# A change to a kernel

A Trainium2 kernel in raw Bass. Each change is traced through the code before it is run; then its result is given, and at the end why.

## The inputs

From the reference program:

~~~python
kernel_name = 'mk_gnn_ffn_d1_gnn_r8_fc1e0b'
~~~

The reference program's inputs, by name, type and shape:

~~~text
x: float32 [12500, 256]
src: int32 [200000]
dst: int32 [200000]
edge_weight: float32 [200000]
L0_gnn_c1_w1: float32 [256, 256]
L0_gnn_c1_b1: float32 [256]
L0_gnn_c1_w2: float32 [256, 256]
L0_gnn_c1_b2: float32 [256]
L0_gnn_c1_g: float32 [256]
L0_gnn_c1_b: float32 [256]
L0_gnn_bn1_g: float32 [256]
L0_gnn_bn1_b: float32 [256]
L0_gnn_c2_w1: float32 [256, 256]
L0_gnn_c2_b1: float32 [256]
L0_gnn_c2_w2: float32 [256, 256]
L0_gnn_c2_b2: float32 [256]
L0_gnn_c2_g: float32 [256]
L0_gnn_c2_b: float32 [256]
L0_gnn_bn2_g: float32 [256]
L0_gnn_bn2_b: float32 [256]
L0_ffn_Wr: float32 [256, 8]
L0_ffn_br: float32 [8]
L0_ffn_W1: float32 [8, 256, 256]
L0_ffn_b1: float32 [8, 256]
L0_ffn_g1: float32 [8, 256]
L0_ffn_be1: float32 [8, 256]
L0_ffn_m1: float32 [8, 256]
L0_ffn_v1: float32 [8, 256]
L0_ffn_W2: float32 [8, 256, 256]
L0_ffn_b2: float32 [8, 256]
L0_ffn_g2: float32 [8, 256]
L0_ffn_be2: float32 [8, 256]
L0_ffn_m2: float32 [8, 256]
L0_ffn_v2: float32 [8, 256]
L0_ffn_Wo: float32 [8, 256, 256]
L0_ffn_bo: float32 [8, 256]
~~~

## The kernel

This version passes the check below. Parts that the changes do not touch are left out, as marked.

~~~python
def build(nc, a, out):
    import math
    import concourse.bass as bass
    from concourse import mybir
    from contextlib import ExitStack
    fp32, f32r, i32 = mybir.dt.float32, mybir.dt.float32r, mybir.dt.int32
    ALU, ACT, AX = mybir.AluOpType, mybir.ActivationFunctionType, mybir.AxisListType
    P = 128
    N, C = a["x"].shape
    E = a["src"].shape[0]
    NX = a["L0_ffn_Wr"].shape[1]
    KC = C // P
    TPC = 4
    CH = TPC * P
    NCH = -(-N // CH)
    ET = -(-E // P)
    GT = 4
    GE = GT * P
    NG = -(-E // GE)
    GB = -(-NG // P)
    GW = GB * P
    TW = NG + NG % 2
    NB = -(-N // P)
# ... lines 24 to 29 left out
    USED = [[3, 2, 1, 0], [3, 2, 1, 0, 4]]
    RUNS = [(m, n, w, win) for w, runs in SHEETS for m, n, win in runs]
    SEGS, SHEET = [], []
# ... lines 33 to 40 left out
    SHEET_S = [sum(count for count, w in SHEET[:i]) for i in range(len(SHEET) + 1)]
    FGL = [SEG_G[SHEET_S[len(used)]] for used in USED]
    FG = FGL[1]
    FB = -(-FG // P)
    FR = [min(P, FG - b * P) for b in range(FB)]
    seg_of = [k for k, (n, w, win) in enumerate(SEGS) for _ in range(n)]
    SLOPE, FLOOR = 5, 15
# ... lines 48 to 73 left out
    def sem(name):
        return top.enter_context(nc.semaphore(name))
# ... lines 76 to 97 left out
    ZERO_Q = [q + 5 for q in HOT_Q]
# ... lines 99 to 113 left out
    with top:
        ident = sb(top, "ident", [P, P])
# ... lines 116 to 118 left out
        ones_row = sb(top, "ones_row", [1, P])
# ... lines 120 to 150 left out
        src_col = sb(edges, "src_col", [P, GT * TW], i32)
        rel_col = sb(edges, "rel_col", [P, GT * TW])
        ew_col = sb(edges, "ew_col", [P, GT * TW])
        base_row = sb(edges, "base_row", [1, GW], i32)
        lane = sb(edges, "lane", [P, P])
        far = sb(edges, "far", [1, 1], i32)
        seg_i = sb(edges, "seg_i", [1, len(SEGS)], i32)
        key_col = sb(edges, "key_col", [P, GT * FG])
        low_col = sb(edges, "low_col", [P, GT * FG])
# ... lines 160 to 165 left out
        def first_layer():
            with ExitStack() as s:
# ... lines 168 to 171 left out
                raw = {"src": in_agg(0, i32), "dst": in_agg(1, i32), "ew": in_agg(2)}
                src_f, dst_f = in_agg(3), in_agg(4)
                col_row, rel_row, past_row, key_row, high_row, low_row = (
                    agg[:, 1, i * FB * GE:(i + 1) * FB * GE].rearrange("p (b e) -> p b e", e=GE) for i in range(6))
                high_i = agg[:, 1, 6 * FB * GE:7 * FB * GE].bitcast(i32).rearrange("p (b e) -> p b e", e=GE)
# ... lines 177 to 180 left out
                past_c = sb(s, "past_c", [P, FB])
# ... lines 182 to 185 left out
                seg_row = sb(s, "seg_row", [1, FB * P])
                last_row, win_row = sb(s, "last_row", [1, FB * P]), sb(s, "win_row", [1, FB * P])
                seg_c, shift_c = sb(s, "seg_c", [P, 3 * FB]), sb(s, "shift_c", [P, FB])
                tile_min, window_f = sb(s, "tile_min", [P, FB * GT]), sb(s, "window_f", [P, FB * GT])
                window_i = sb(s, "window_i", [P, FB * GT], i32)
                group_min = sb(s, "group_min", [P, GB])
                group_max = sb(s, "group_max", [P, GB])
                span = sb(s, "span", [P, 1])
                limit = sb(s, "limit", [P, GB])
                base_i = sb(s, "base_i", [GB, P], i32)
                prow = [sb(s, f"prow{i}", [P, P]) for i in range(3)]
                brow = sb(s, "brow", [1, 2 * C])
                X = [sb(s, f"a_x{i}", [P, TPC, C]) for i in range(3)]
# ... lines 199 to 202 left out
                pT = [ps(s, f"a_pt{i}", [P, KC * CH]) for i in range(2)]
# ... lines 204 to 206 left out
                cent_a, cent_v = sem("a_cent_a"), sem("a_cent_v")
                turned, evac = sem("a_turned"), sem("a_evac")
                init, clear = sem("init"), sem("clear")
# ... lines 210 to 233 stand in the diff
                bounds = [(ready[c] + 1, (c + 1) * CH) for c in range(FRONT_C[0], NCH - 1) if ready[c] + 1 < NG]
                least_of_groups = [(FGL[0], bounds[0][0], 0)] + [
                    (lo, hi, node) for (lo, node), (hi, _) in zip(bounds, bounds[1:] + [(NG, N)]) if hi > lo]
                full_blocks, last_groups, last_edges = NG // P, E // GE - (NG // P) * P, E % GE
                n_index = 1 + bool(last_groups) + bool(last_edges)
                with nc.Block() as block:
                    @block.sync
                    def _(g):
                        def load(c):
# ... lines 243 to 245 left out
                            for j, k, r, d in rows(a["x"], c):
                                g.dma_start(X[c % 3][0:r, j:j + k, :], d).then_inc(rows_in[c % 3], 16)
# ... lines 248 to 261 left out
                    def _(g):
                        g.memset(ident[:, :], 0.0).then_inc(init, 1)
                        g.wait_ge(init, 1)
                        g.affine_select(out=ident[:, :], in_=ident[:, :], compare_op=ALU.not_equal, fill=1.0, base=0,
                                        pattern=[[-1, P]], channel_multiplier=1).then_inc(init, 1)
                        g.memset(eps_ln[:, :], LN_EPS).then_inc(init, 1)
                        g.memset(eps_ffn[:, :], FFN_EPS).then_inc(init, 1)
                        g.memset(wr_raw[:, :, :], 0.0).then_inc(init, 1)
                        g.memset(br_col[:, :], 0.0).then_inc(init, 1)
                        g.memset(ones_row[:, :], 1.0).then_inc(init, 1)
                        g.iota(lane[:, :], pattern=[[1, P]], base=0, channel_multiplier=0,
                               allow_small_or_imprecise_dtypes=True).then_inc(init, 1)
                        g.memset(one_col[:, :], 1.0).then_inc(init, 1)
                        g.memset(zero_col[:, :], 0.0).then_inc(init, 1)
# ... lines 276 to 284 left out
                        ins.then_inc(init, 1)
# ... lines 286 to 292 left out
                        g.wait_ge(clear, 3)
                        for n, dram, landed in (("src", a["src"], src_in), ("dst", a["dst"], dst_in),
                                                ("ew", a["edge_weight"], ew_in)):
                            lo = full_blocks * P * GE
                            g.dma_start(raw[n][:, 0:full_blocks, :],
                                        dram[0:lo].rearrange("(b p e) -> p b e", p=P, e=GE)).then_inc(landed, 16)
                            if last_groups:
                                g.dma_start(raw[n][0:last_groups, GB - 1, :],
                                            dram[lo:lo + last_groups * GE].rearrange("(p e) -> p e", e=GE)).then_inc(landed, 16)
                            if last_edges:
                                lo += last_groups * GE
                                g.dma_start(raw[n][last_groups:last_groups + 1, GB - 1, 0:last_edges],
                                            dram[lo:E].rearrange("(p e) -> p e", p=1)).then_inc(landed, 16)
                                if n == "dst":
                                    need = GE - last_edges
                                    g.dma_start(raw[n][last_groups:last_groups + 1, GB - 1, last_edges:GE],
                                                dram[E - need:E].rearrange("(p e) -> p e", p=1)).then_inc(landed, 16)
                        g.wait_ge(init, 6)
                        g.dma_start(bo_sb[:, :], a["L0_ffn_bo"]).then_inc(par_in, 16)
                        g.dma_start(br_col[0:NX, :], a["L0_ffn_br"].rearrange("(p n) -> p n", n=1)).then_inc(par_in, 16)
                        g.dma_start(wr_raw[:, :, 0:NX], a["L0_ffn_Wr"].rearrange("(k p) n -> p k n", p=P)).then_inc(par_in, 16)
                        for i, n in enumerate(conv_names):
                            g.dma_start(prow[2][KC * i:KC * (i + 1), :],
                                        a[n].rearrange("(m p) -> m p", p=P)).then_inc(par_in, 16)
                        for layer in range(2):
                            for i, n in enumerate(("g", "b", "be", "m", "v")):
# ... lines 319 to 324 stand in the diff
                        g.dma_start(w1[:, :, :], conv_weight("w1", 0)).then_inc(w1_in, 16)
                        for l in range(2):
                            g.dma_start(brow[0:1, l * C:(l + 1) * C],
                                        a[f"L0_gnn_c{l + 1}_b1"].rearrange("(p n) -> p n", p=1)).then_inc(bias_in, 16)
                        g.wait_ge(init, 4)
                        for i in range(NCH + 4):
                            c = i - 2
                            if 0 <= c < NCH:
                                g.wait_ge(turned, c + 1)
                                if c >= 2:
                                    g.wait_ge(prod, c - 1)
                                nn = nodes(c)
# ... lines 337 to 342 stand in the diff
                                if c >= 2:
                                    g.wait_ge(turned, c - 1)
                                for j, r in tiles(c)[0:TPC - 1]:
                                    ins = g.activation(Y[c % 2][0:r, j, :], X[c % 3][0:r, j, :], ACT.Identity,
# ... lines 347 to 356 left out
                            if c < NCH:
                                g.wait_ge(aggr, c + 1)
                                for j, k, r in groups(c):
                                    v = mv_of(c)[0:r, j:j + k, 1]
# ... lines 361 to 367 stand in the diff
                                g.wait_ge(idx, SEG)
# ... lines 369 to 392 stand in the diff
                            g.memset(raw[n][:, GB - 1, :], 0).then_inc(clear, 1)
                        for i in range(NCH + 4):
                            c = i - 1
                            if 0 <= c < NCH:
                                if c >= 2:
                                    g.wait_ge(turned, c - 1)
                                if len(tiles(c)) == TPC:
                                    j, r = tiles(c)[TPC - 1]
                                    g.tensor_scalar(Y[c % 2][0:r, j, :], X[c % 3][0:r, j, :], mv_of(c)[0:r, j, 0:1], None,
                                                    ALU.subtract).then_inc(cent_v, 1)
# ... lines 403 to 408 left out
                            if 0 <= c < NCH:
# ... lines 410 to 415 left out
                                for j, r in tiles(c):
                                    ins = g.scalar_tensor_tensor(
                                        H[c % 3][0:r, j, :], pH[c % 2][0:r, j, :], mv_of(c)[0:r, j, 1:2], b1_all[0][0:r, :],
                                        ALU.mult, ALU.add)
                                ins.then_inc(biased, 1)
                            c = i
                            if c < NCH:
                                g.wait_ge(rows_in[c % 3], dma_value(c, 3))
                                for j, r in tiles(c):
                                    ins = g.bn_stats(ST[c % 2][0:r, j, :], X[c % 3][0:r, j, :])
# ... lines 426 to 431 left out
                                for j, k, r in groups(c):
                                    ins = g.tensor_scalar(mv_of(c)[0:r, j:j + k, 2], mv_of(c)[0:r, j:j + k, 0], -1.0, None, ALU.mult)
                                ins.then_inc(minus, 1)
                            if i == 1:
                                flat = pH[1][:, :, :].rearrange("p j n -> p (j n)")
                                g.wait_ge(side_p, BIASES)
                                for l in range(2):
# ... lines 439 to 468 stand in the diff
                                                    flat[0:1, SEG_G[k]:SEG_G[k + m]].rearrange("o (m n) -> o m n", n=n), AX.X, ALU.min)
                                if FG < FB * P:
                                    g.tensor_copy(seg_row[:, FG:FB * P], flat[0:1, FG:FB * P])
                                g.tensor_copy(base_f[:, :], flat[0:GB, 0:P]).then_inc(idx, 1)
                                g.wait_ge(idx, GMIN)
                                for (m, n, w, win), k in zip(RUNS, RUN_S):
                                    g.tensor_copy(seg_row[:, SEG_G[k]:SEG_G[k + m]].rearrange("o (m n) -> o m n", n=n),
                                                  seg_min[:, k:k + m].unsqueeze(2).broadcast_to([1, m, n]))
                                g.tensor_copy(base_i[:, :], base_f[:, :])
# ... lines 478 to 530 stand in the diff
                                for layer in range(2):
                                    ins = g.tensor_reduce(least[:, 1 + layer:2 + layer], seg_min[:, 0:SHEET_S[len(USED[layer])]], AX.X, ALU.max)
                                ins.then_inc(late, 1)
                                g.wait_ge(late, 2)
                                g.tensor_tensor(under_row, least_row, base_r, ALU.subtract)
                                g.tensor_tensor(over_row, base_r, most_row, ALU.subtract)
                                for layer in range(2):
                                    v = least[:, 1 + layer:2 + layer]
                                    ins = g.tensor_scalar(v, v, float(W_SEG - FRONT_C[layer] * CH), None, ALU.add)
                                ins.then_inc(late, 1)
                                g.wait_ge(late, 3)
                                g.tensor_reduce(least[:, 0:1], under_row, AX.X, ALU.max)
                                g.tensor_reduce(least[:, 3:4], over_row, AX.X, ALU.max).then_inc(late, 1)
                                g.wait_ge(late, 4)
                                g.tensor_reduce(least[:, 4:5], least[:, 0:4], AX.X, ALU.max).then_inc(late, 1)
# ... lines 546 to 563 stand in the diff
                        g.wait_ge(base_ld, 16)
                        g.wait_ge(window_st, 16 * FB)
                        g.memset(base_i[0:1, 0:1], 0)
                    @block.tensor
                    def _(g):
                        g.wait_ge(init, 2)
                        for i in range(NCH + 4):
                            c = i - 2
                            if 0 <= c < NCH:
# ... lines 573 to 575 left out
                                if c >= 2:
                                    g.wait_ge(evac, c - 1)
                                if c + 1 == I_REL:
                                    g.wait_ge(idx, GMIN)
# ... lines 580 to 586 stand in the diff
                                    g.wait_ge(par_v, 1)
                                for j, r in tiles(c):
                                    for k in range(KC):
# ... lines 590 to 595 stand in the diff
                                if c == 0:
                                    g.wait_ge(w1_in, 16)
                                if c == 1:
# ... lines 599 to 606 left out
                            if i == 1:
                                flat = pH[1][:, :, :].rearrange("p j n -> p (j n)")
                                g.wait_ge(init, 7)
                                g.wait_ge(bias_in, 32)
# ... lines 611 to 662 stand in the diff
        F0 = [f * GT for f in FGL]
        NTL = [ET - f for f in F0]
        NQL = [NG - f for f in FGL]
# ... lines 666 to 672 left out
        far_sem = {n: sem(f"far_{n}") for n in ("idx", "gathered", "landed", "onehot", "sums", "added", "fixed", "split",
                                                "whole", "turned", "kept", "stored")}
# ... lines 675 to 691 left out
        def hot(layer, t):
            f, j = HOT_G[layer][t // GT], t % GT
            n, w, win = SEGS[seg_of[f]]
# ... lines 695 to 753 left out
        for layer in range(2):
            at = []
            for k in ADD_SEQ[layer]:
                i, j = SEG_AT[k]
                last = unit_at[layer][NB * (USED[layer].index(i) + 1) - 1]
# ... lines 759 to 766 left out
        for layer in range(2):
# ... lines 768 to 770 left out
            at, last = [], ZERO_Q[layer] + 3 - gap
            for c in seq:
                last = max(free[c], last + gap if last + gap < n_q - 4 else last)
# ... lines 774 to 789 left out
        def aggregate(layer):
            with ExitStack() as s:
# ... lines 792 to 840 left out
                def turns(g, start=None, window=None, tile=None, after=None, chunk=None):
# ... lines 842 to 857 left out
                with nc.Block() as block:
                    @block.sync
                    def _(g):
                        if layer == 0:
                            g.wait_ge(window_st, 16 * FB)
# ... lines 863 to 866 left out
                        def load(a):
# ... lines 868 to 870 left out
                            if hg == 0 and i in MADE[layer]:
                                last = made.index(SHEET_S[i + 1] - 1)
# ... lines 873 to 894 left out
                    def _(g):
                        def gather(t):
# ... lines 897 to 900 left out
                            g.indirect_dma_start(G[t % R], None, h_dram[layer], bass.IndirectOffsetOnAxis(
                                ap=src_col[:, col:col + 1], axis=0)).then_inc(ga[t % R], 16)
# ... lines 903 to 907 left out
                        def tile(q, j):
                            g.tensor_copy(far_idx[:, :], src_col[:, bass.ds(q + j * TW, 1)]).then_inc(far_sem["idx"], 1)
# ... lines 910 to 921 left out
                    def _(g):
                        def hot_products(t):
                            f, j, m, w, win = hot(layer, t)
# ... lines 925 to 1006 left out
                    def _(g):
                        def clear(m, part=0, parts=1):
# ... lines 1009 to 1046 left out
                        if layer == 0:
                            for k in range(KC):
                                g.activation(agg[:, k, 0:UPPER[0]], zero_col[:, :].broadcast_to([P, UPPER[0]]), ACT.Copy).then_inc(agg_set, 1)
# ... lines 1050 to 1110 left out
                    def _(g):
# ... lines 1112 to 1121 left out
                        def hot_rows(t):
                            f, j, m, w, win = hot(layer, t)
# ... lines 1124 to 1130 left out
                        def hot_add(t):
                            f, j, m, w, win = hot(layer, t)
# ... lines 1133 to 1150 left out
                        def seg_add(n):
# ... lines 1152 to 1159 left out
                            win = agg[:, :, bass.ds(base, w)]
# ... lines 1161 to 1201 left out
                        for q in range(NQ):
# ... lines 1203 to 1209 left out
                            win = agg[:, :, bass.ds(base, wide)]
# ... lines 1211 to 1249 left out
                        def tile(q, j):
# ... lines 1251 to 1256 left out
                            win = agg[:, :, bass.ds(base, P)]
# ... lines 1258 to 1968 left out
        def sb_right(name, shape, dt=fp32):
            return top.enter_context(nc.sbuf_tensor(name, shape, dt, side="right"))
# ... lines 1971 to 1997 left out
~~~

## The check

Each version is built for the chip and then run in the instruction-level simulator with its race detector on. The run must end, and the outputs must be finite and agree with the reference within bounds. A version can fail by a data race, a semaphore race, a deadlock, NaN or inf, wrong values, a read of memory that it has not written, or a refusal by the build. The simulator fills memory that was never written with NaN and refuses most reads of bytes that still belong to an earlier tile.

## Change 1, to the kernel above

~~~diff
--- before.py
+++ after.py
@@ -210,24 +210,22 @@
                 w1_in, bias_in, par_in = sem("w1_in"), sem("bias_in"), sem("par_in")
                 src_in, dst_in, ew_in = sem("src_in"), sem("dst_in"), sem("ew_in")
                 spread_v = sem("spread_v")
-                idx = sem("idx")
+                idx, edge, spans = sem("idx"), sem("edge"), sem("spans")
                 side_p = sem("side_p")
-                BIASES, MINS, SEG_COLS, SPANS, TURNS = 1, 2, 3, 4, 4
+                BIASES, MINS, SEG_COLS, TURNS = 1, 2, 3, 3
                 turn_a, par_v = sem("turn_a"), sem("par_v")
                 base_st, base_ld = sem("base_st"), sem("base_ld")
                 late = sem("late")
-                SRC, DST, MIN, MAX, HIGH_I, HIGH, LOW = range(1, 8)
-                REL = LOW + GB
-                GMIN = REL + 2
-                (SEG, SEGC, SHIFT, COL, WINDOW, WINDOW_I, TILE_REL, PAST, KEY_IN, PAST_C, KEY, WIDE, FAR_MAX, WIDE_MAX,
-                 SPAN) = range(GMIN + 1, GMIN + 16)
-                SPAN_ALL, FAR = SPAN + 1, SPAN + 3
+                (SRC, DST, HIGH, HIGH_N, LOW, REL, SHIFT, COL, WINDOW, WINDOW_I, TILE_REL, KEY_HIGH, PAST, KEY_IN, KEY) = range(1, 16)
+                MIN, TILE_MIN, MAX, HIGH_I, GMIN, SEG, SEGC, GMAX, PAST_C, WIDE, FAR_MAX, WIDE_MAX = range(1, 13)
+                SPAN, SPAN_ALL, FAR = 1, 2, 4
                 per = (KC * CH) // GE
                 turns = [(what, list(range(lo, min(lo + per, GB))))
                          for lo in range(0, GB, per) for what in ("src", "ew", "dst")] + [("front", [b]) for b in range(FB)]
                 NT = len(turns)
-                I_INDEX, I_REL, I_SEG, I_BASE, I_TURN = 5, 6, 7, 8, 9
-                I_PAR = I_TURN + NT
+                I_INDEX, I_REL, I_SEG, I_TURN = 5, 6, 7, 8
+                I_BASE, I_PAR = I_TURN + NT, I_TURN + NT + 1
+                SPANS = TURNS + NT + 1
                 assert I_PAR < NCH
                 def mv_of(c):
                     return ln1[:, c * TPC:(c + 1) * TPC, :]
@@ -319,6 +317,44 @@
                                 w = NX * KC
                                 g.dma_start(prow[layer][w * i:w * (i + 1), :],
                                             a[f"L0_ffn_{n}{layer + 1}"].rearrange("e (m p) -> (e m) p", p=P)).then_inc(par_in, 16)
+                        low, last, win = (seg_c[:, n * FB:(n + 1) * FB] for n in range(3))
+                        by_tile = [v.rearrange("p b (j e) -> p (b j) e", e=P) for v in (rel_row, col_row)]
+                        g.wait_ge(src_in, 16 * n_index)
+                        g.tensor_copy(src_f[:, :, :], raw["src"][:, :, :]).then_inc(edge, 1)
+                        g.wait_ge(dst_in, 16 * (n_index + bool(last_edges)))
+                        g.tensor_copy(dst_f[:, :, :], raw["dst"][:, :, :]).then_inc(edge, 1)
+                        g.wait_ge(idx, HIGH_I)
+                        g.tensor_copy(high_row, high_i).then_inc(edge, 1)
+                        g.wait_ge(edge, HIGH)
+                        g.tensor_scalar(low_row, high_row, float(P), None, ALU.mult).then_inc(edge, 1)
+                        g.wait_ge(edge, HIGH_N)
+                        g.tensor_tensor(low_row, low_row, src_f[:, 0:FB, :], ALU.subtract).then_inc(edge, 1)
+                        g.wait_ge(idx, MAX)
+                        g.tensor_tensor(dst_f[:, :, :], dst_f[:, :, :], group_min[:, :].unsqueeze(2).broadcast_to([P, GB, GE]),
+                                        ALU.subtract).then_inc(edge, 1)
+                        g.wait_ge(idx, SEGC)
+                        g.tensor_tensor(shift_c[:, :], group_min[:, 0:FB], low, ALU.subtract).then_inc(edge, 1)
+                        g.wait_ge(edge, SHIFT)
+                        g.tensor_tensor(col_row[:, :, :], dst_f[:, 0:FB, :], shift_c[:, :].unsqueeze(2).broadcast_to([P, FB, GE]),
+                                        ALU.add).then_inc(edge, 1)
+                        for b in range(FB):
+                            ins = g.tensor_scalar(window_f[:, b * GT:(b + 1) * GT], tile_min[:, b * GT:(b + 1) * GT],
+                                                  low[:, b:b + 1], last[:, b:b + 1], ALU.subtract, ALU.min)
+                        ins.then_inc(edge, 1)
+                        g.wait_ge(edge, WINDOW)
+                        g.tensor_copy(window_i[:, :], window_f[:, :]).then_inc(edge, 1)
+                        g.tensor_tensor(by_tile[0], by_tile[1], window_f[:, :].unsqueeze(2).broadcast_to([P, FB * GT, P]),
+                                        ALU.subtract).then_inc(edge, 1)
+                        for b in range(FB):
+                            ins = g.tensor_scalar(key_row[:, b, :], high_row[:, b, :], win[:, b:b + 1], None, ALU.mult)
+                        ins.then_inc(edge, 1)
+                        g.wait_ge(edge, KEY_HIGH)
+                        for b in range(FB):
+                            ins = g.tensor_scalar(past_row[:, b, :], rel_row[:, b, :], win[:, b:b + 1], -65536.0, ALU.is_ge, ALU.mult)
+                        ins.then_inc(edge, 1)
+                        g.tensor_tensor(key_row, key_row, rel_row[:, :, :], ALU.add).then_inc(edge, 1)
+                        g.wait_ge(edge, KEY_IN)
+                        g.tensor_tensor(key_row, key_row, past_row, ALU.add).then_inc(edge, 1)
                     N_PAR = 3 + len(conv_names) + 10
                     @block.scalar
                     def _(g):
@@ -337,6 +373,24 @@
                                 g.activation(YT[c % 2][:, :, 0:nn],
                                              pT[c % 2][:, :].rearrange("p (k n) -> p k n", k=KC)[:, :, 0:nn],
                                              ACT.Copy).then_inc(evac, 1)
+                            if I_TURN <= i < I_TURN + NT:
+                                what, bs = turns[i - I_TURN]
+                                dstbuf = {"src": src_col, "ew": ew_col, "dst": rel_col, "front": None}[what]
+                                g.wait_ge(side_p, TURNS + i - I_TURN + 1)
+                                if what == "front":
+                                    b, r = bs[0], FR[bs[0]]
+                                    for n, x in enumerate((key_col, low_col)):
+                                        ins = g.activation(
+                                            x[:, :].rearrange("p (j f) -> p j f", f=FG)[:, :, b * P:b * P + r],
+                                            pT[(i - 1) % 2][:, n * GE:(n + 1) * GE].rearrange("p (j f) -> p j f", f=P)[:, :, 0:r],
+                                            ACT.Copy)
+                                    bs = []
+                                for n, gb in enumerate(bs):
+                                    ins = g.activation(
+                                        dstbuf[:, :].rearrange("p (j q) -> p j q", q=TW)[:, :, gb * P:min((gb + 1) * P, TW)],
+                                        pT[(i - 1) % 2][:, n * GE:(n + 1) * GE].rearrange("p (j q) -> p j q", q=P)[
+                                            :, :, 0:min(P, TW - gb * P)], ACT.Copy)
+                                ins.then_inc(turn_a, 1)
                             c = i - 1
                             if 0 <= c < NCH:
                                 g.wait_ge(minus, c + 1)
@@ -361,7 +415,7 @@
                                     ins = g.activation(v, v, ACT.Sqrt, bias=eps_ln[0:r, :])
                                 ins.then_inc(sd, 1)
                             if i == I_BASE:
-                                g.wait_ge(idx, WINDOW_I)
+                                g.wait_ge(edge, WINDOW_I)
                                 for b, r in enumerate(FR):
                                     g.dma_start(window_dram[b * P:b * P + r, :], window_i[0:r, b * GT:(b + 1) * GT]).then_inc(window_st, 16)
                             if i == I_SEG:
@@ -369,24 +423,6 @@
                                 g.dma_start(base_dram, base_i[:, :]).then_inc(base_st, 16)
                                 g.wait_ge(base_st, 16)
                                 g.dma_start(base_row[:, :], base_dram.rearrange("(o b) p -> o (b p)", o=1)).then_inc(base_ld, 16)
-                            if I_TURN <= i < I_TURN + NT:
-                                what, bs = turns[i - I_TURN]
-                                dstbuf = {"src": src_col, "ew": ew_col, "dst": rel_col, "front": None}[what]
-                                g.wait_ge(side_p, TURNS + i - I_TURN + 1)
-                                if what == "front":
-                                    b, r = bs[0], FR[bs[0]]
-                                    for n, x in enumerate((key_col, low_col)):
-                                        ins = g.activation(
-                                            x[:, :].rearrange("p (j f) -> p j f", f=FG)[:, :, b * P:b * P + r],
-                                            pT[(i - 1) % 2][:, n * GE:(n + 1) * GE].rearrange("p (j f) -> p j f", f=P)[:, :, 0:r],
-                                            ACT.Copy)
-                                    bs = []
-                                for n, gb in enumerate(bs):
-                                    ins = g.activation(
-                                        dstbuf[:, :].rearrange("p (j q) -> p j q", q=TW)[:, :, gb * P:min((gb + 1) * P, TW)],
-                                        pT[(i - 1) % 2][:, n * GE:(n + 1) * GE].rearrange("p (j q) -> p j q", q=P)[
-                                            :, :, 0:min(P, TW - gb * P)], ACT.Copy)
-                                ins.then_inc(turn_a, 1)
                     @block.vector
                     def _(g):
                         for n in ("src", "dst", "ew"):
@@ -439,30 +475,34 @@
                                     ins = g.tensor_copy(b1_all[l][:, :], flat[:, l * C:(l + 1) * C])
                                 ins.then_inc(spread_v, 1)
                             if i == I_INDEX:
-                                g.wait_ge(clear, 3)
-                                g.wait_ge(src_in, 16 * n_index)
-                                g.tensor_copy(src_f[:, :, :], raw["src"][:, :, :]).then_inc(idx, 1)
-                                g.wait_ge(dst_in, 16 * (n_index + bool(last_edges)))
-                                g.tensor_copy(dst_f[:, :, :], raw["dst"][:, :, :]).then_inc(idx, 1)
-                                g.wait_ge(idx, DST)
+                                g.wait_ge(edge, DST)
                                 g.tensor_reduce(group_min[:, :], dst_f[:, :, :], AX.X, ALU.min).then_inc(idx, 1)
-                                g.tensor_reduce(group_max[:, :], dst_f[:, :, :], AX.X, ALU.max)
                                 g.tensor_reduce(tile_min[:, :], dst_f[:, 0:FB, :].rearrange("p b (j e) -> p (b j) e", e=P), AX.X,
                                                 ALU.min).then_inc(idx, 1)
+                                g.tensor_reduce(group_max[:, :], dst_f[:, :, :], AX.X, ALU.max).then_inc(idx, 1)
                                 g.tensor_single_scalar(high_i, raw["src"][:, 0:FB, :], P.bit_length() - 1,
                                                        ALU.arith_shift_right).then_inc(idx, 1)
-                                g.wait_ge(idx, HIGH_I)
-                                g.tensor_copy(high_row, high_i).then_inc(idx, 1)
-                                g.wait_ge(idx, HIGH)
-                                g.scalar_tensor_tensor(low_row, high_row, float(P), src_f[:, 0:FB, :], ALU.mult,
-                                                       ALU.subtract).then_inc(idx, 1)
+                            if i == I_TURN + NT // 2:
+                                g.tensor_tensor(group_max[:, :], group_max[:, :], group_min[:, :], ALU.subtract).then_inc(idx, 1)
+                                g.wait_ge(edge, PAST)
+                                g.tensor_reduce(past_c[:, :], past_row, AX.X, ALU.min).then_inc(idx, 1)
+                                g.wait_ge(init, 11)
+                                g.wait_ge(idx, GMAX)
+                                g.scalar_tensor_tensor(limit[:, :], group_max[:, :], float(SLOPE), limit[:, :], ALU.mult,
+                                                       ALU.is_ge).then_inc(idx, 1)
+                                g.wait_ge(idx, WIDE)
+                                for b, r in enumerate(FR):
+                                    ins = g.scalar_tensor_tensor(group_max[0:r, b:b + 1], past_c[0:r, b:b + 1], -P / 65536.0,
+                                                                 group_max[0:r, b:b + 1], ALU.mult, ALU.max)
+                                ins.then_inc(idx, 1)
+                                g.wait_ge(idx, FAR_MAX)
+                                g.scalar_tensor_tensor(group_max[:, :], limit[:, :], float(P), group_max[:, :],
+                                                       ALU.mult, ALU.max).then_inc(idx, 1)
+                            if i == I_BASE - 1:
+                                g.wait_ge(idx, WIDE_MAX)
+                                g.tensor_reduce(span[:, :], group_max[:, :], AX.X, ALU.max).then_inc(spans, 1)
                             if i == I_REL:
                                 flat = pT[(i - 1) % 2]
-                                g.wait_ge(idx, MAX)
-                                for e in range(GB):
-                                    g.tensor_scalar(dst_f[:, e, :], dst_f[:, e, :], group_min[:, e:e + 1], None,
-                                                    ALU.subtract).then_inc(idx, 1)
-                                g.tensor_tensor(group_max[:, :], group_max[:, :], group_min[:, :], ALU.subtract).then_inc(idx, 1)
                                 g.wait_ge(side_p, MINS)
                                 for (m, n, w, win), k in zip(RUNS, RUN_S):
                                     g.tensor_reduce(seg_min[:, k:k + m],
@@ -478,53 +518,12 @@
                                 g.tensor_copy(seg_i[:, :], seg_min[:, :]).then_inc(idx, 1)
                             if i == I_SEG:
                                 flat = pT[(i - 1) % 2]
-                                low, last, win = (seg_c[:, n * FB:(n + 1) * FB] for n in range(3))
-                                by_tile = [v.rearrange("p b (j e) -> p (b j) e", e=P) for v in (rel_row, col_row)]
                                 g.wait_ge(side_p, SEG_COLS)
                                 g.tensor_copy(seg_c[:, :], flat[:, 0:3 * FB]).then_inc(idx, 1)
-                                g.wait_ge(idx, SEGC)
-                                g.tensor_tensor(shift_c[:, :], group_min[:, 0:FB], low, ALU.subtract).then_inc(idx, 1)
-                                g.wait_ge(idx, SHIFT)
-                                for b in range(FB):
-                                    ins = g.tensor_scalar(col_row[:, b, :], dst_f[:, b, :], shift_c[:, b:b + 1], None, ALU.add)
-                                ins.then_inc(idx, 1)
-                                for b in range(FB):
-                                    ins = g.tensor_scalar(window_f[:, b * GT:(b + 1) * GT], tile_min[:, b * GT:(b + 1) * GT],
-                                                          low[:, b:b + 1], last[:, b:b + 1], ALU.subtract, ALU.min)
-                                ins.then_inc(idx, 1)
-                                g.wait_ge(idx, WINDOW)
-                                g.tensor_copy(window_i[:, :], window_f[:, :]).then_inc(idx, 1)
-                                g.tensor_tensor(by_tile[0], by_tile[1], window_f[:, :].unsqueeze(2).broadcast_to([P, FB * GT, P]),
-                                                ALU.subtract).then_inc(idx, 1)
-                                g.wait_ge(idx, TILE_REL)
-                                for b in range(FB):
-                                    ins = g.tensor_scalar(past_row[:, b, :], rel_row[:, b, :], win[:, b:b + 1], None, ALU.is_ge)
-                                ins.then_inc(idx, 1)
-                                for b in range(FB):
-                                    ins = g.scalar_tensor_tensor(key_row[:, b, :], high_row[:, b, :], win[:, b:b + 1], rel_row[:, b, :],
-                                                                 ALU.mult, ALU.add)
-                                ins.then_inc(idx, 1)
-                                g.wait_ge(idx, KEY_IN)
-                                g.tensor_reduce(past_c[:, :], past_row, AX.X, ALU.max).then_inc(idx, 1)
-                                g.scalar_tensor_tensor(key_row, past_row, -65536.0, key_row, ALU.mult, ALU.add).then_inc(idx, 1)
-                                g.wait_ge(idx, KEY)
-                                g.wait_ge(init, 11)
-                                g.scalar_tensor_tensor(limit[:, :], group_max[:, :], float(SLOPE), limit[:, :], ALU.mult,
-                                                       ALU.is_ge).then_inc(idx, 1)
-                                g.wait_ge(idx, WIDE)
-                                for b, r in enumerate(FR):
-                                    ins = g.scalar_tensor_tensor(group_max[0:r, b:b + 1], past_c[0:r, b:b + 1], float(P),
-                                                                 group_max[0:r, b:b + 1], ALU.mult, ALU.max)
-                                ins.then_inc(idx, 1)
-                                g.wait_ge(idx, FAR_MAX)
-                                g.scalar_tensor_tensor(group_max[:, :], limit[:, :], float(P), group_max[:, :],
-                                                       ALU.mult, ALU.max).then_inc(idx, 1)
-                                g.wait_ge(idx, WIDE_MAX)
-                                g.tensor_reduce(span[:, :], group_max[:, :], AX.X, ALU.max).then_inc(idx, 1)
                             if i == I_BASE:
                                 flat = pT[(i - 1) % 2]
                                 g.wait_ge(side_p, SPANS)
-                                g.tensor_reduce(span[0:1, :], flat[0:1, 0:P], AX.X, ALU.max).then_inc(idx, 1)
+                                g.tensor_reduce(span[0:1, :], flat[0:1, 0:P], AX.X, ALU.max).then_inc(spans, 1)
                                 g.wait_ge(late, 1)
                                 g.wait_ge(base_ld, 16)
                                 g.tensor_copy(base_r, base_row[:, :])
@@ -546,18 +545,18 @@
                                 g.wait_ge(late, 5)
                                 g.tensor_scalar(least[:, 5:6], least[:, 4:5], 0.0, float(P), ALU.is_gt, ALU.mult).then_inc(late, 1)
                                 g.wait_ge(late, 6)
-                                g.wait_ge(idx, SPAN_ALL)
+                                g.wait_ge(spans, SPAN_ALL)
                                 g.tensor_tensor(span[0:1, :], span[0:1, :], least[:, 5:6], ALU.max).then_inc(late, 1)
                                 g.wait_ge(late, 7)
                                 g.tensor_scalar(least[:, 6:7], span[0:1, :], float(P), float(P), ALU.is_ge, ALU.mult).then_inc(late, 1)
                                 g.wait_ge(late, 8)
                                 g.tensor_tensor(span[0:1, :], span[0:1, :], least[:, 6:7], ALU.add).then_inc(late, 1)
                                 g.wait_ge(late, 9)
-                                g.tensor_copy(far[:, :], span[0:1, :]).then_inc(idx, 1)
-                                g.wait_ge(idx, SPAN_ALL + 1)
-                                g.tensor_single_scalar(far[:, :], far[:, :], P.bit_length() - 1, ALU.arith_shift_right).then_inc(idx, 1)
+                                g.tensor_copy(far[:, :], span[0:1, :]).then_inc(spans, 1)
+                                g.wait_ge(spans, SPAN_ALL + 1)
+                                g.tensor_single_scalar(far[:, :], far[:, :], P.bit_length() - 1, ALU.arith_shift_right).then_inc(spans, 1)
                             if i == I_PAR:
-                                g.wait_ge(side_p, TURNS + NT + 1)
+                                g.wait_ge(side_p, SPANS + 1)
                                 for k, (dst, w) in enumerate(((ffn_p[0], 5 * NX * KC), (ffn_p[1], 5 * NX * KC), (conv_p, 10 * KC))):
                                     ins = g.tensor_copy(dst[:, :], pT[(i - 1) % 2][:, k * P:k * P + w])
                                 ins.then_inc(par_v, 1)
@@ -580,7 +579,7 @@
                                 if c + 1 == I_SEG:
                                     g.wait_ge(idx, SEGC)
                                 if c + 1 == I_BASE:
-                                    g.wait_ge(idx, SPAN_ALL)
+                                    g.wait_ge(spans, SPAN_ALL)
                                 if I_TURN <= c + 1 < I_TURN + NT:
                                     g.wait_ge(turn_a, c + 1 - I_TURN + 1)
                                 if c + 1 == I_PAR:
@@ -590,6 +589,51 @@
                                         ins = g.transpose(pT[b][:, k * CH + j * P:k * CH + j * P + r],
                                                           Y[b][0:r, j, k * P:(k + 1) * P], ident[0:r, 0:r])
                                 ins.then_inc(turned, 1)
+                            side = pT[(i - 1) % 2]
+                            if i == I_REL:
+                                g.wait_ge(evac, i - 2)
+                                g.wait_ge(idx, MIN)
+                                for b in range(1, FB):
+                                    g.transpose(side[0:1, b * P:(b + 1) * P], group_min[:, b:b + 1], ident[:, :])
+                                g.transpose(side[0:GB, 0:P], group_min[:, :], ident[:, :]).then_inc(side_p, 1)
+                            if i == I_SEG:
+                                g.wait_ge(evac, i - 2)
+                                g.wait_ge(idx, SEG)
+                                g.wait_ge(init, 11)
+                                for n, row in enumerate((seg_row, last_row, win_row)):
+                                    for b in range(FB):
+                                        ins = g.matmul(side[:, n * FB + b:n * FB + b + 1], row[:, b * P:(b + 1) * P], ones_row[:, 0:1],
+                                                       start=True, stop=True)
+                                ins.then_inc(side_p, 1)
+                            if i == I_BASE:
+                                g.wait_ge(evac, i - 2)
+                                g.wait_ge(spans, SPAN)
+                                g.transpose(side[0:1, 0:P], span[:, :], ident[:, :]).then_inc(side_p, 1)
+                            if I_TURN <= i < I_TURN + NT:
+                                what, bs = turns[i - I_TURN]
+                                srcbuf = {"src": src_f, "ew": raw["ew"], "dst": dst_f, "front": None}[what]
+                                g.wait_ge(evac, i - 2)
+                                if what == "ew":
+                                    g.wait_ge(ew_in, 16 * n_index)
+                                g.wait_ge(edge, KEY if what == "front" else REL)
+                                if what == "front":
+                                    b, r = bs[0], FR[bs[0]]
+                                    for n, row in enumerate((key_row, low_row)):
+                                        for j in range(GT):
+                                            ins = g.transpose(side[:, (n * GT + j) * P:(n * GT + j) * P + r],
+                                                              row[0:r, b, j * P:(j + 1) * P], ident[0:r, 0:r])
+                                    bs = []
+                                for n, gb in enumerate(bs):
+                                    for j in range(GT):
+                                        ins = g.transpose(side[:, (n * GT + j) * P:(n * GT + j + 1) * P],
+                                                          srcbuf[:, gb, j * P:(j + 1) * P], ident[:, :])
+                                ins.then_inc(side_p, 1)
+                            if i == I_PAR:
+                                g.wait_ge(evac, i - 2)
+                                g.wait_ge(par_in, 16 * N_PAR)
+                                for k, w in enumerate((5 * NX * KC, 5 * NX * KC, 10 * KC)):
+                                    ins = g.transpose(side[:, k * P:k * P + w], prow[k][0:w, :], ident[0:w, 0:w])
+                                ins.then_inc(side_p, 1)
                             c = i - 3
                             if 0 <= c < NCH:
                                 g.wait_ge(evac, c + 1)
@@ -611,52 +655,6 @@
                                 for l in range(2):
                                     ins = g.matmul(flat[:, l * C:(l + 1) * C], ones_row[:, :], brow[0:1, l * C:(l + 1) * C],
                                                    start=True, stop=True)
-                                ins.then_inc(side_p, 1)
-                            side = pT[(i - 1) % 2]
-                            if i == I_REL:
-                                g.wait_ge(evac, i - 2)
-                                g.wait_ge(idx, MIN)
-                                for b in range(1, FB):
-                                    g.transpose(side[0:1, b * P:(b + 1) * P], group_min[:, b:b + 1], ident[:, :])
-                                g.transpose(side[0:GB, 0:P], group_min[:, :], ident[:, :]).then_inc(side_p, 1)
-                            if i == I_SEG:
-                                g.wait_ge(evac, i - 2)
-                                g.wait_ge(idx, SEG)
-                                g.wait_ge(init, 11)
-                                for n, row in enumerate((seg_row, last_row, win_row)):
-                                    for b in range(FB):
-                                        ins = g.matmul(side[:, n * FB + b:n * FB + b + 1], row[:, b * P:(b + 1) * P], ones_row[:, 0:1],
-                                                       start=True, stop=True)
-                                ins.then_inc(side_p, 1)
-                            if i == I_BASE:
-                                g.wait_ge(evac, i - 2)
-                                g.wait_ge(idx, SPAN)
-                                g.transpose(side[0:1, 0:P], span[:, :], ident[:, :]).then_inc(side_p, 1)
-                            if I_TURN <= i < I_TURN + NT:
-                                what, bs = turns[i - I_TURN]
-                                srcbuf = {"src": src_f, "ew": raw["ew"], "dst": dst_f, "front": None}[what]
-                                g.wait_ge(evac, i - 2)
-                                if what == "ew":
-                                    g.wait_ge(ew_in, 16 * n_index)
-                                if what == "front":
-                                    g.wait_ge(idx, KEY)
-                                if what == "front":
-                                    b, r = bs[0], FR[bs[0]]
-                                    for n, row in enumerate((key_row, low_row)):
-                                        for j in range(GT):
-                                            ins = g.transpose(side[:, (n * GT + j) * P:(n * GT + j) * P + r],
-                                                              row[0:r, b, j * P:(j + 1) * P], ident[0:r, 0:r])
-                                    bs = []
-                                for n, gb in enumerate(bs):
-                                    for j in range(GT):
-                                        ins = g.transpose(side[:, (n * GT + j) * P:(n * GT + j + 1) * P],
-                                                          srcbuf[:, gb, j * P:(j + 1) * P], ident[:, :])
-                                ins.then_inc(side_p, 1)
-                            if i == I_PAR:
-                                g.wait_ge(evac, i - 2)
-                                g.wait_ge(par_in, 16 * N_PAR)
-                                for k, w in enumerate((5 * NX * KC, 5 * NX * KC, 10 * KC)):
-                                    ins = g.transpose(side[:, k * P:k * P + w], prow[k][0:w, :], ident[0:w, 0:w])
                                 ins.then_inc(side_p, 1)
         R, RO = 16, 12
         RG, ROG, AG = R // GT, RO // GT, 2
~~~

### Trace

1. Hunks in order.
- Semaphores: `edge` and `spans` are added and the count names of `idx` are redefined. `I_TURN` goes 9 to 8, `I_BASE` moves behind the turns, and `TURNS` goes 4 to 3 with `SPANS = TURNS + NT + 1`.
- Pool: a tail of arithmetic on `src_f, dst_f, high_row, low_row, shift_c, col_row, window_f, window_i, rel_row, key_row, past_row`, counting on `edge`.
- Scalar: the turn evacuation moves ahead of the `c = i - 1` work. The window store waits on `edge`.
- Vector: loses the index arithmetic. Keeps the reductions and the shift, and does the `group_max` chain at `I_TURN + NT // 2` and `span` at `I_BASE - 1`. `FAR` steps count on `spans`.
- PE: the guard before reuse of the span bank now waits on `spans`. The side blocks move ahead of the `c = i - 3` matmuls, and turns wait on `edge`.

2. Counts on `edge`. The tuple has 15 names for `range(1, 16)`. Pool increments in order: src copy 1, dst copy 2, high copy 3, multiply by P 4, subtract 5 (LOW), dst subtract 6 (REL), shift 7, col 8, window 9, window_i 10, by_tile 11, key multiply 12, past 13, key+rel 14, key+past 15. Every name matches its instruction. Loops over `b` increment once, on the last instruction. Each Q7 core is strict FIFO, so that completion covers the earlier trips.

3. Counts on `idx`. Vector at i=5: min 1, tile_min 2, max 3, high_i 4. At i=6: `base_f` copy 5 (GMIN), `seg_i` 6 (SEG). At i=7: `seg_c` 7. At `I_TURN + NT // 2`: difference 8, past_c 9, limit 10, far max 11, wide max 12. All twelve names agree. The removed GB increments of the per-block subtraction left together with `REL = LOW + GB`. `spans`: span 1, row max 2, far copy 3, shift 4, equal to SPAN, SPAN_ALL, SPAN_ALL+1, FAR. No printed line waits on `FAR`; the left-out lines cannot be judged.

4. Counts on `side_p`. Biases 1, mins 2 (i=6), segment columns 3 (i=7). Turn k increments to 4+k, and Scalar waits `TURNS + i - I_TURN + 1` = 4+k. I_BASE = 8+NT makes 4+NT = `SPANS`, and I_PAR = 9+NT makes `SPANS + 1`. I_PAR keeps its old value, so `assert I_PAR < NCH` is unaffected.

5. Does Vector still see loaded data after losing `wait_ge(clear, 3)` and the DMA waits? It waits `edge, DST`. Pool's second copy stands behind `wait_ge(src_in, ...)` and `wait_ge(dst_in, ...)`, and Pool issued those loads after `wait_ge(clear, 3)`. So `raw["src"]` is settled when `high_i` is shifted from it, and `dst_f` when it is reduced. For PE, `raw["ew"]` stays under `ew_in`.

6. Pool overwrites `dst_f` in place; could Vector still be reading? The three reductions of `dst_f` are idx 1, 2, 3, and Pool waits `idx, MAX` = 3. `group_min` (1) is complete as well. The one broadcast tensor_tensor replaces GB tensor_scalar calls with the same subtraction.

7. Pool's own read-after-write. The Trainium skill's GPSIMD reference says consecutive Pool instructions are no barrier between cores; here every operand stays in its own partition, and waits exist besides.
- high_row 3 is waited before the multiply, 4 before the subtract; src_f 1 is covered.
- shift 7 is waited before col, and 7 covers REL.
- WINDOW 9 covers col 8 before by_tile.
- KEY_HIGH 12 covers rel_row 11 before past and before `key_row + rel_row`.
- KEY_IN 14 covers past 13 before the final add.
- low/last/win come from `seg_c`, idx 7, waited; tile_min is idx 2.

No pair is left open.

8. Operand legality. All Pool operands are SBUF; the PSUM reads (`flat`) stay on Vector and Scalar. The scalars are [P,1] slices or immediates, both fp32. The int32 conversions are tensor_copy. The scalar_tensor_tensor forms were split into tensor_scalar and tensor_tensor. The Trainium skill gives no refusal for compare or min on that engine.

9. Arithmetic. past_row is now 0 or -65536, a product that may be -0. `past_c` uses min, giving -65536 if any edge is past. Multiplying by -P/65536 gives 128 or 0, as the old max times 128. key = high·win + rel + past_row, equal to the old key; integers of this size are exact in fp32. low = high·P − src, unchanged in sign. `window_i` receives whole numbers.

10. Vector's late block. `group_max` (idx 3) is read at the mid turn; Vector has already waited GMIN 5. `limit` waits GMAX 8 and init 11. The far-max loop waits WIDE 10, which includes past_c 9. past_c waits `edge, PAST`. If NT were 1, the mid-turn block still precedes the `I_BASE - 1` block, which waits WIDE_MAX 12.

11. PSUM reuse. At PE iteration i, side = pT[(i-1)%2] holds chunk i-3, and `wait_ge(evac, i - 2)` covers it. Scalar at i evacuates chunk i-2, in the other buffer. The next chunk into side is c = i-1 at iteration i+1, so c+1 = i. Guards: I_REL on GMIN (`base_f` is the last PSUM reader), I_SEG on SEGC, turns on turn_a k+1, I_BASE on SPAN_ALL (the row max has read it), I_PAR on par_v. Moving side earlier inside the iteration keeps all of these in front.

12. Deadlock: PE side waits now hold up the c=i-3 matmuls. PE 6 needs idx MIN from Vector 5; PE 7 needs SEG from Vector 6, which needs side_p 2 from PE 6. Turns need REL or KEY from Pool, which needs at latest SEGC from Vector 7, fed by PE 7. PE I_BASE needs SPAN from Vector I_BASE-1, which needs PAST from Pool. Even if Vector i needs the product of PE i, each side wait points to an earlier Vector iteration. Scalar i waits side_p from PE i, whose evac i-2 comes from Scalar i-1. PE i+1 waits turn_a from Scalar i. No cycle appears.

13. Moved I_BASE. Vector writes `base_r` and reads `base_row` after base_ld, issued by Scalar at I_SEG. Left-out lines place `base_r`. If it aliases index rows, side_p SPANS follows PE's front turns, which waited KEY, so Pool is finished with those rows. `window_dram` stores wait WINDOW_I 10 at I_BASE, and `window_st` is still waited at Vector's end.

14. Names. Pool's `low, last, win, by_tile` are defined there before use; printed Vector lines no longer use `low` or `last`. The incrementer of `late` to 1 is in unseen, unchanged lines.

15. Weighing: every count, guard and moved read closes on a printed line. The riskiest new access is Pool's in-place rewrite of `dst_f`, against Vector's reductions before it and PE's turns after it. `g.wait_ge(idx, MAX)` closes the first, and `g.wait_ge(edge, KEY if what == "front" else REL)` the second. The residual risk is a builder rule for Pool or an unseen use of a renamed count. The forecast is a pass.

Verdict before the run: it passes the check (chance of passing: 84 in 100).

### Result

The version passed the check. It also gave the right result on a Trainium2 chip.

## Why change 1 passed

A near version failed with a data race:

~~~text
PsumBankConflict: PSUM bank conflict (core 0): DVE READ(a_pt0) and the earlier PE WRITE(a_pt0) both use PSUM bank 0, partitions 0-31, and nothing orders them: the earlier instruction is PE instruction #317 and engine DVE is only synchronized with PE instructions through #307.
Prior Instruction I-1745 :  PE Matmult out=[dt.float32@a_pt0_set+128:[[1024, 128], [1, 80]]] in=[dt.float32@ident_set:[[128, 80], [1, 80]], dt.float32@prow1_set:[[128, 80], [1, 128]]] start_tensor_calc=True stop_tensor_calc=True is_transpose=True tile_size=(128, 128) tile_position=(0, 0) 
[cut]
~~~

From that version to this one:

~~~diff
--- before.py
+++ after.py
@@ -557,5 +557,5 @@
                                 g.tensor_single_scalar(far[:, :], far[:, :], P.bit_length() - 1, ALU.arith_shift_right).then_inc(spans, 1)
                             if i == I_PAR:
-                                g.wait_ge(side_p, TURNS + NT + 1)
+                                g.wait_ge(side_p, SPANS + 1)
                                 for k, (dst, w) in enumerate(((ffn_p[0], 5 * NX * KC), (ffn_p[1], 5 * NX * KC), (conv_p, 10 * KC))):
                                     ins = g.tensor_copy(dst[:, :], pT[(i - 1) % 2][:, k * P:k * P + w])
~~~

The place that could most easily break is the count for the last side product. PE now increments `side_p` in this order: biases 1, minima 2, segment columns 3, the turns 4 to 3+NT, the span row 4+NT, the parameter transposes 5+NT. Before the change the span row came ahead of the turns, `TURNS` was 4, and `TURNS + NT + 1` meant 5+NT. With `TURNS` at 3 the same expression is 4+NT, which the span transpose already meets.

The line that keeps the order is `g.wait_ge(side_p, SPANS + 1)`, with `SPANS = TURNS + NT + 1`, so Vector waits for 5+NT. The near version kept `TURNS + NT + 1`. Its message names a PE transpose from `prow1` with 80 partitions into `a_pt0`, which is the k = 1 product of the `I_PAR` block. It reports a DVE read of `a_pt0` synchronized with PE only through #307, while that transpose is #317. The reader is likely the `g.tensor_copy(dst[:, :], pT[(i - 1) % 2]...)` in the same block, the first Vector read behind the changed wait, though the printed part of the message does not show it.

The deciding rule is in the message: a PE write and a DVE read of one bank and quadrant need an order. The Trainium skill's PSUM page says the same and calls the overlap a hardware error. The near version on a chip: not run.

The trace in hindsight. The forecast was right. Step 4 decided it: it gives `side_p` the values 4+NT for the span row and `SPANS + 1` for the parameters, and the near version differs only there. Step 11 also holds on recount: the next chunk written to `side` is c = i-1, under the guards at c+1 = i. The pass settles for the simulator the doubts of steps 8 and 13, whether Pool takes those operands and whether the place of `base_r` does harm, though not where it lies; step 13 rested on left-out lines, as did the remarks on `FAR` in step 3 and on `late` in step 14. The correct result on the chip agrees.

To carry over. When a producer moves past others that increment the same semaphore, list its increments in the new order and recompute every wait threshold, above all an expression whose text stayed the same while a constant in it changed.
